# A change to a kernel

A Trainium2 kernel in raw Bass. Each change is traced through the code before it is run; then its result is given, and at the end why.

## The inputs

From the reference program:

~~~python
kernel_name = 'mk_macaron_d1_jaxref_r2_50e679'
~~~

The reference program's inputs, by name, type and shape:

~~~text
L0_attn_x: float32 [4, 4096, 512]
L0_attn_qkv_w: float32 [1536, 512]
L0_attn_qkv_b: float32 [1536]
L0_attn_rpb: float32 [16, 25]
L0_attn_proj_w: float32 [512, 512]
L0_attn_proj_b: float32 [512]
L0_ffn_weight: float32 [512, 512]
L0_ffn_bias: float32 [512]
~~~

## The kernel

This version passes the check below. Parts that the changes do not touch are left out, as marked.

~~~python
from contextlib import ExitStack
import concourse.bass as bass
from concourse import mybir
ALU = mybir.AluOpType
ACT = mybir.ActivationFunctionType
AX = mybir.AxisListType
F32 = mybir.dt.float32
F16 = mybir.dt.float16
BF16 = mybir.dt.bfloat16
F8 = mybir.dt.float8e4
I32 = mybir.dt.int32
RMAX = bass.bass_isa.ReduceOp.max
P = 128
C = 512
KC = C // P
BATCH, LENGTH = 4, 4096
TOKENS = BATCH * LENGTH
GROUP = 512
SUB = GROUP // P
GROUPS = TOKENS // GROUP
GROUPS_PER_BATCH = LENGTH // GROUP
BLOCK = 32
BLOCKS = SUB * C // BLOCK
FP6_MAX = 7.5
# ... lines 25 to 28 left out
CHUNK = 32
# ... lines 30 to 36 left out
LN_STEPS = 8
LN_UP = 2.0 ** 11
W_UP = 2.0 ** 14
P_UP = 2.0 ** 14
FP8_UP = 2.0 ** 6
TIE = 2.0 ** -27
PARTS = ((0, 0), (0, 1), (1, 0))
class Turn:
    def __init__(self, h, u, U=2):
        self.h, self.u, self.U = h, u, U
    def back(self, k):
        v = self.u - k
        return Turn(self.h + v // self.U, v % self.U, self.U)
# ... lines 50 to 52 left out
    def within(self, count):
        return not isinstance(self.h, int) or 0 <= self.n < count
def need(eng, sem, count):
    if not isinstance(count, int) or count > 0:
        eng.wait_ge(sem, count)
def take(eng, s):
    eng.sem_inc(s["passed"], 1)
def steps(eng, U, first, last, end, body):
    for h in range(first):
        for u in range(U):
            body(Turn(h, u, U))
    with eng.Fori(first, last) as h:
        for u in range(U):
            body(Turn(h, u, U))
    for n in range(U * last, end):
        body(Turn(n // U, n % U, U))
class Consts:
    pass
def setup(nc, ctx, wctx, k, ins, scratch):
    def keep(name, shape, dt, c=None):
        return (c or ctx).enter_context(nc.sbuf_tensor(name, shape, dt))
    k.ident = keep("ident", [P, P], F16)
# ... lines 75 to 80 stand in the diff
    k.qk_bias = keep("qk_bias", [P, 8], F32)
    k.sc = keep("sc", [P, 16], F32)
    k.tie = keep("tie", [P, 1], F32)
    k.minus_half = keep("minus_half", [P, SUB], F32)
    k.window_bias = keep("window_bias", [P, 3, KC, 2, WIN], F32)
    k.w_qkv = keep("w_qkv", [P, 2, KC, 3 * C], F16, wctx)
    k.D_FFN, k.S_KV, k.S_Q, k.D_S, k.D_PROJ = (k.sc[:, i:i + 1] for i in range(5))
    with ExitStack() as tmp:
        def sb(name, shape, dt):
            return tmp.enter_context(nc.sbuf_tensor(name, shape, dt))
        def sem(name):
            return tmp.enter_context(nc.semaphore(name))
# ... lines 93 to 96 left out
        brow = sb("brow", [1, C], F32)
        bhi = sb("bhi", [1, 3, C], BF16)
        am = sb("am", [P, BLOCKS], F32)
# ... lines 100 to 108 left out
        hi = sb("hi_w", [P, 5, KC, C], F16)
        lo = sb("lo_w", [P, 5, KC, C], F16)
# ... lines 111 to 114 left out
        s2 = sb("s2", [P, 8], F32)
# ... lines 116 to 119 left out
        t_hi = tmp.enter_context(nc.psum_tensor("t_hi_w", [P, 2, KC, C], F16))
        t_lo = tmp.enter_context(nc.psum_tensor("t_lo_w", [P, 2, KC, C], F16))
        in_ffn, in_qkv, in_proj = sem("in_ffn"), sem("in_qkv"), sem("in_proj")
        in_bias, in_rpb, in_rows = sem("in_bias"), sem("in_rpb"), sem("in_rows")
        padded, wb_spread = sem("padded"), sem("wb_spread")
        pool_step, dve_step, act_step = sem("pool_step"), sem("dve_step"), sem("act_step")
        rpb_zero, wb_masked, maxed = sem("rpb_zero"), sem("wb_masked"), sem("maxed")
        ident_done, zero_done = sem("ident_done"), sem("zero_done")
        div_done, near_done, ffn_done = sem("div_done"), sem("near_done"), sem("ffn_done")
        w_scaled, lo_ffn = sem("w_scaled"), sem("lo_ffn")
        local_max, scaled, hi_done, lo_done = sem("local_max"), sem("scaled"), sem("hi_done"), sem("lo_done")
        turned, out_hi, out_lo, rows_done = sem("turned_w"), sem("out_hi"), sem("out_lo"), sem("rows_done")
# ... lines 132 to 135 left out
        NM = len(matrices)
        with nc.Block() as block:
            @block.sync
            def _(sp):
                sp.dma_start(raw_ffn[:], ins["ffn_w"].rearrange("(o p) i -> p o i", p=P)).then_inc(in_ffn, 16)
                sp.dma_start(raw_qkv[:], ins["qkv_w"].rearrange("(o p) i -> p o i", p=P)).then_inc(in_qkv, 16)
                sp.dma_start(raw_proj[:], ins["proj_w"].rearrange("(o p) i -> p o i", p=P)).then_inc(in_proj, 16)
                with nc.allow_non_contiguous_dma("biases, once"):
                    sp.dma_start(qb[:], ins["qkv_b"].rearrange("(o p) -> p o", p=P)).then_inc(in_bias, 16)
                row = ins["qkv_b"].rearrange("(a n) -> a n", a=1)[:, 2 * C:3 * C]
# ... lines 146 to 152 stand in the diff
                        sp.dma_start(raw_rpb[q:q + 1, :, q:q + 2 * K - 1],
                                     ins["rpb"].rearrange("(a h) j -> a h j", a=1)).then_inc(in_rpb, 16)
                    sp.wait_ge(zero_done, 1)
                    for part in range(2):
                        for at in (0, NS + TOKENS):
                            sp.dma_start(scratch["k"][part, :, :, at:at + NS].rearrange("g p c -> p g c"),
                                         zeros[:, 0:KC * NS].rearrange("p (g c) -> p g c", g=KC)).then_inc(padded, 16)
                            sp.dma_start(scratch["v"][part, at:at + NS, :], zeros[0:NS, :]).then_inc(padded, 16)
                    sp.wait_ge(wb_masked, 1)
                    for h in range(HG):
# ... lines 163 to 166 left out
                for part in range(3):
                    sp.dma_start(k.bias_ffn[part:part + 1, :], bhi[:, part, :]).then_inc(in_rows, 16)
# ... lines 169 to 171 left out
            def _(pool):
                done = [0]
                def link(op):
                    done[0] += 1
                    op.then_inc(pool_step, 1)
                    pool.wait_ge(pool_step, done[0])
# ... lines 178 to 207 left out
            def _(dve):
                done = [0]
                def link(op):
                    done[0] += 1
                    op.then_inc(dve_step, 1)
                    dve.wait_ge(dve_step, done[0])
                bw = [P, BLOCKS, BLOCK]
# ... lines 215 to 246 left out
                for i, w in ((1, raw_qkv), (2, raw_proj)):
                    dve.tensor_reduce(out=mx[:, i:i + 1], in_=w[:].rearrange("p o i -> p (o i)"), axis=AX.X, op=ALU.max,
                                      apply_absolute_value=True)
                dve.tensor_reduce(out=mx[:, 3:4], in_=qb[:], axis=AX.X, op=ALU.max,
                                  apply_absolute_value=True).then_inc(local_max, 1)
# ... lines 252 to 258 left out
                ts = dve.tensor_scalar
                ts(s2[:, 0:4], inv[:], W_UP, None, ALU.mult).then_inc(scaled, 1)
# ... lines 261 to 267 left out
                dve.tensor_tensor(out=blocks(fw), in0=blocks(r_near[:]), in1=wsc[:].unsqueeze(2).to_broadcast(bw),
                                  op=ALU.mult).then_inc(ffn_done, 1)
                dve.wait_ge(hi_done, NM)
                dve.scalar_tensor_tensor(out=lo[:, NM - 1], in0=raw_ffn[:], scalar=s2[:, 0:1], in1=hi[:, NM - 1],
                                         op0=ALU.mult, op1=ALU.subtract).then_inc(lo_ffn, 1)
                dve.wait_ge(scaled, 1)
                ts(k.D_FFN, e2[:, 0:1], 0.5 / (W_UP * LN_UP), None, ALU.mult)
                link(ts(s2[:, 4:5], inv[:, 0:1], W_UP * LN_UP, None, ALU.mult))
                link(ts(s2[:, 5:6], s2[:, 3:4], float(HEAD_DIM) ** -0.5, None, ALU.mult))
                link(ts(s2[:, 7:8], e2[:, 3:4], 1.0 / W_UP, None, ALU.mult))
                link(dve.scalar_tensor_tensor(out=k.S_KV, in0=e2[:, 1:2], scalar=1.0 / (W_UP * LN_UP), in1=s2[:, 3:4],
                                              op0=ALU.mult, op1=ALU.mult))
                ts(k.S_Q, k.S_KV, float(HEAD_DIM) ** -0.5, None, ALU.mult)
                dve.tensor_tensor(out=k.D_S, in0=s2[:, 7:8], in1=s2[:, 7:8], op=ALU.mult)
                dve.scalar_tensor_tensor(out=k.D_PROJ, in0=e2[:, 2:3], scalar=1.0 / W_UP, in1=s2[:, 7:8],
                                         op0=ALU.mult, op1=ALU.mult)
# ... lines 284 to 290 stand in the diff
                        link(dve.tensor_tensor(out=brow[:], in0=brow[:], in1=bhi[:, part, :], op=ALU.subtract))
                dve.engine_nop().then_inc(rows_done, 1)
                dve.wait_ge(wb_spread, 3 * HG * 16)
                for e, variants in enumerate(((1, 0), (0, 0), (0, 2))):
                    for j, v in enumerate(variants):
                        dve.tensor_copy(k.window_bias[:, e, :, j, :], wb[:, v])
                for c, (w, i, dst) in enumerate(matrices):
                    dve.wait_ge(turned, 2 * c + 2)
                    dve.tensor_copy(dst[1], t_lo[:, c % 2]).then_inc(out_lo, 1)
            @block.scalar
            def _(act):
                act.wait_ge(div_done, 1)
                act.activation(q_near[:], y[:], ACT.Copy, scale=1.0 / FP8_UP, saturate=False).then_inc(near_done, 1)
                act.wait_ge(ident_done, 1)
                act.activation(q_low[:], y[:], ACT.Identity, bias=k.tie[:, 0:1], scale=1.0 / FP8_UP,
                               saturate=False).then_inc(near_done, 1)
                act.wait_ge(scaled, 1)
                for c, (w, i, dst) in enumerate(matrices):
                    if c < NM - 1:
                        act.activation(w, w, ACT.Copy, scale=s2[:, i:i + 1]).then_inc(w_scaled, 1)
                        act.wait_ge(w_scaled, c + 1)
                        act.copy(hi[:, c], w).then_inc(hi_done, 1)
                    else:
                        act.wait_ge(ffn_done, 1)
                        act.activation(hi[:, c], w, ACT.Copy, scale=s2[:, i:i + 1]).then_inc(hi_done, 1)
                for c, (w, i, dst) in enumerate(matrices):
                    act.wait_ge(turned, 2 * c + 1)
                    act.copy(dst[0], t_hi[:, c % 2]).then_inc(out_hi, 1)
            @block.tensor
            def _(pe):
                pe.wait_ge(ident_done, 1)
                for c in range(NM):
                    if c < NM - 1:
                        pe.wait_ge(lo_done, c + 1)
# ... lines 325 to 333 left out
def layer_norm_stats(pool, k, sems, t, mv, stat, up):
    ve, r, sq, rn, nb = (stat[:, i] for i in range(5))
    chain, count = sems["chain"], t.n * LN_STEPS
    def link(i, op):
        op.then_inc(chain, 1)
        pool.wait_ge(chain, count + i)
        take(pool, sems)
    tt, ts = pool.tensor_tensor, pool.tensor_scalar
    link(1, ts(ve, mv[:, :, 1], LN_EPS, None, ALU.add))
    link(2, tt(out=r, in0=ve, in1=k.minus_half[:], op=ALU.pow))
    link(3, tt(out=sq, in0=r, in1=r, op=ALU.mult))
    link(4, tt(out=sq, in0=sq, in1=ve, op=ALU.mult))
    link(5, ts(sq, sq, -0.5 * up, 1.5 * up, ALU.mult, ALU.add))
    link(6, tt(out=rn, in0=sq, in1=r, op=ALU.mult))
    link(7, tt(out=nb, in0=mv[:, :, 0], in1=rn, op=ALU.mult))
    link(8, ts(nb, nb, -1.0, None, ALU.mult))
def ffn_phase(nc, k, tag, src, dst):
    RING = 8
    src_v = src.rearrange("(t p s) c -> p t (s c)", p=P, s=SUB)
    dst_v = dst.rearrange("(t p s) c -> p t (s c)", p=P, s=SUB)
    W = SUB * C
    LAG_LN, LAG_Q, LAG_LO, LAG_T, LAG_MM, LAG_OUT = range(1, 7)
    with ExitStack() as ctx:
        def sb(name, shape, dt):
            return ctx.enter_context(nc.sbuf_tensor(tag + name, shape, dt))
        def sem(name):
            return ctx.enter_context(nc.semaphore(tag + name))
        xr = sb("x_ring", [P, RING * W], F32)
        xn = sb("xn", [P, 2, W], F32)
        q8 = sb("q8", [P, 2, W], F8)
        xd = sb("xd", [P, 2, W], F32)
        hi = sb("hi", [P, 2, W], F16)
        lo = sb("lo", [P, 2, W], F16)
        hi_t = sb("hi_t", [P, 2, KC, GROUP], F16)
        lo_t = sb("lo_t", [P, 2, KC, GROUP], F16)
        bst = sb("bst", [P, 2, SUB, 6], F32)
        mv = sb("mv", [P, 2, SUB, 2], F32)
        stat = sb("stat", [P, 2, 5, SUB], F32)
        am = sb("am", [P, 2, BLOCKS], F32)
        scale = sb("scale", [P, 2, BLOCKS], F32)
        scale_up = sb("scale_up", [P, 2, BLOCKS], F32)
        rscale = sb("rscale", [P, 2, BLOCKS], F32)
        t_hi = ctx.enter_context(nc.psum_tensor(tag + "t_hi", [P, KC, GROUP], F16))
        t_lo = ctx.enter_context(nc.psum_tensor(tag + "t_lo", [P, KC, GROUP], F16))
        acc = ctx.enter_context(nc.psum_tensor(tag + "acc", [P, SUB, C], F32))
        loaded = [sem(f"loaded{i}") for i in range(2)]
        stored = [sem(f"stored{i}") for i in range(2)]
# ... lines 381 to 386 left out
        blocks = lambda t: t.rearrange("p (b c) -> p b c", c=BLOCK)
        bw = [P, BLOCKS, BLOCK]
        def run(eng, body):
            steps(eng, 2, RING // 2 + 1, GROUPS // 2, GROUPS + LAG_OUT, body)
        with nc.Block() as block:
            @block.sync
            def _(sp):
                def body(t):
                    if t.within(GROUPS):
                        need(sp, s["averaged"], t.n - 1)
                        u = t.back(RING)
                        if u.within(GROUPS):
                            need(sp, stored[u.u], 16 * (u.h + 1))
                        sp.dma_start(xr[:, slot(t)], src_v[:, bass.ds(t.n, 1), :]).then_inc(loaded[t.u], 16)
                    u = t.back(LAG_OUT)
                    if u.within(GROUPS):
                        need(sp, s["summed"], SUB * (u.n + 1))
                        sp.dma_start(dst_v[:, bass.ds(u.n, 1), :], xr[:, slot(u)]).then_inc(stored[u.u], 16)
# ... lines 405 to 443 left out
                        dve.tensor_copy(lo_t[:, u.u], t_lo[:]).then_inc(s["lo_out"], 1)
# ... lines 445 to 454 left out
            def _(act):
                def body(t):
                    u = t.back(LAG_LN)
                    if u.within(GROUPS):
# ... lines 459 to 461 left out
                        for i in range(SUB):
                            op = act.activation(xn[:, u.u, i * C:(i + 1) * C], xr[:, sub_at(u, i)], ACT.Identity,
                                                bias=stat[:, u.u, 4, i:i + 1], scale=stat[:, u.u, 3, i:i + 1])
# ... lines 465 to 471 left out
                    if u.within(GROUPS):
                        need(act, s["divided"], u.n + 1)
                        take(act, s)
                        act.activation(q8[:, u.u], xn[:, u.u], ACT.Identity, bias=k.tie[:, 0:1], scale=1.0 / FP8_UP,
                                       saturate=False).then_inc(s["rounded"], 1)
# ... lines 477 to 481 left out
            def _(pool):
                def body(t):
                    u = t.back(LAG_Q)
                    if u.within(GROUPS):
                        need(pool, s["scales"], u.n + 1)
                        x = blocks(xn[:, u.u])
                        pool.tensor_tensor(out=x, in0=x, in1=rscale[:, u.u].unsqueeze(2).to_broadcast(bw),
                                           op=ALU.mult).then_inc(s["divided"], 1)
                    u = t.back(LAG_LO)
                    if u.within(GROUPS):
                        need(pool, s["hi_done"], u.n + 1)
                        need(pool, s["turned_lo"], u.n - 1)
                        pool.tensor_tensor(out=lo[:, u.u], in0=xd[:, u.u], in1=hi[:, u.u],
                                           op=ALU.subtract).then_inc(s["lo_done"], 1)
                    u = t
                    if u.within(GROUPS):
                        need(pool, s["averaged"], u.n + 1)
                        take(pool, s)
                        layer_norm_stats(pool, k, s, u, mv[:, u.u], stat[:, u.u], 1.0)
                run(pool, body)
            @block.tensor
            def _(pe):
                def body(t):
                    u = t.back(LAG_T)
                    if u.within(GROUPS):
                        for x, dst, ready, free, done in ((hi, t_hi, "hi_done", "hi_out", "turned_hi"),
# ... lines 508 to 514 left out
                            op.then_inc(s[done], 1)
                    u = t.back(LAG_MM)
                    if u.within(GROUPS):
                        need(pe, s["hi_out"], u.n + 1)
                        need(pe, s["lo_out"], u.n + 1)
                        for i in range(SUB):
                            need(pe, s["summed"], (u.n - 1) * SUB + i + 1)
                            for kc in range(KC):
                                for a, b in PARTS:
                                    pe.matmul(acc[:, i], (hi_t, lo_t)[a][:, u.u, kc, i * P:(i + 1) * P],
                                              k.w_ffn[:, b, kc, :], start=(kc == 0 and (a, b) == (0, 0)), stop=False)
# ... lines 526 to 714 stand in the diff
    dst_v = dst.rearrange("(n p) c -> p n c", p=P)
    UG = GROUP // P
    U = 2 * UG
    LAG_S, LAG_N, LAG_P, LAG_T, LAG_PV, LAG_C, LAG_OUT = range(1, 8)
    CHUNKS = P // CHUNK
    ROWS = PAIRS * KC * 2
    HALF = ROWS // PAIRS
    with ExitStack() as ctx:
        def sb(name, shape, dt):
            return ctx.enter_context(nc.sbuf_tensor("att_" + name, shape, dt))
        def ps(name, shape, dt):
            return ctx.enter_context(nc.psum_tensor("att_" + name, shape, dt))
        def sem(name):
            return ctx.enter_context(nc.semaphore("att_" + name))
# ... lines 729 to 739 left out
        ctx_f = sb("ctx", [P, 2, KC, P], F32)
        ctx_t = [sb(f"ctx_t_{part}", [P, 2, KC, P], F16) for part in ("hi", "lo")]
# ... lines 742 to 745 left out
        q_loaded = [sem(f"q_loaded{i}") for i in range(2)]
        k_loaded = [sem(f"k_loaded{i}") for i in range(2)]
        v_loaded = [sem(f"v_loaded{i}") for i in range(2)]
        x_loaded = [sem(f"x_loaded{i}") for i in range(2)]
        stored = [sem(f"stored{i}") for i in range(2)]
# ... lines 751 to 758 left out
        with nc.Block() as block:
            @block.sync
            def _(sp):
# ... lines 762 to 773 left out
                def body(t):
                    queries_and_keys(t)
                    u = t.back(1)
                    if u.within(GROUPS):
                        need(sp, s["weighted"], (u.n - 1) * UG)
                        sp.wait_ge(s["v_zero"], 2)
                        for part, at in ((0, 0), (0, WIN), (1, 0)):
                            rows = scratch["v"][part, bass.ds(u.n * GROUP, GROUP + 2 * NS), :]
                            windows = bass.AP(rows.tensor, rows.offset, [[C, WIN], [CHUNK * C, GROUP // CHUNK], [1, C]])
                            sp.dma_start(vals[at:at + WIN, u.u, :, part, :], windows).then_inc(v_loaded[u.u], 16)
                    u = t.back(3)
                    if u.within(GROUPS):
                        need(sp, s["summed"], (u.n + 1) * UG)
                        sp.dma_start(dst_v[:, bass.ds(u.n * UG, UG), :], x[:, u.u]).then_inc(stored[u.u], 16)
                    u = t.back(1)
                    if u.within(GROUPS):
                        need(sp, stored[u.u], 16 * u.h)
                        sp.dma_start(x[:, u.u], src_v[:, bass.ds(u.n * UG, UG), :]).then_inc(x_loaded[u.u], 16)
# ... lines 792 to 932 left out
            def _(pe):
# ... lines 934 to 950 left out
                def transposes(u, pair):
                    if pair == 0:
                        need(pe, s["p_lo"], u.n + 1)
                        need(pe, s["out_second"], u.n)
                    else:
                        need(pe, s["out_first"], u.n + 1)
                    for r in range(HALF):
                        op = pe.transpose(t_ps[:, r], prob[:, u.u % 2, pair * HALF + r], k.ident[:])
                    op.then_inc(s["turned"], 1)
# ... lines 960 to 982 left out
                def body(t):
                    w, v, o = t.back(LAG_T), t.back(LAG_PV), t.back(LAG_OUT)
                    if w.within(UNITS):
                        transposes(w, 0)
                    if o.within(UNITS):
                        project(o)
                    if w.within(UNITS):
                        transposes(w, 1)
                    if t.within(UNITS):
                        scores(t)
                    if v.within(UNITS):
                        weigh(v)
                run(pe, body)
def program(nc, x, qkv_w, qkv_b, rpb, proj_w, proj_b, ffn_w, ffn_b, out):
    x = x.rearrange("b l c -> (b l) c")
    out = out.rearrange("b l c -> (b l) c")
    x1 = nc.dram_tensor("x_after_ffn", [TOKENS, C], F32).ap()
    x2 = nc.dram_tensor("x_after_attention", [TOKENS, C], F32).ap()
    scratch = {
        "q": nc.dram_tensor("q_parts", [2, P, KC * TOKENS], F16).ap(),
        "k": nc.dram_tensor("k_parts", [2, KC, P, TOKENS + 2 * NS], F16).ap(),
        "v": nc.dram_tensor("v_parts", [2, TOKENS + 2 * NS, C], F16).ap(),
    }
    ins = dict(qkv_w=qkv_w, qkv_b=qkv_b, rpb=rpb, proj_w=proj_w, proj_b=proj_b, ffn_w=ffn_w, ffn_b=ffn_b)
    k = Consts()
# ... lines 1008 to 1017 stand in the diff
def kernel(**inputs):
    import numpy as np
    import concourse.bacc as bacc
    from concourse.bass_utils import run_bass_kernel_spmd
    nc = bacc.Bacc("TRN2", target_bir_lowering=False, num_devices=1)
    arrays, args = {}, []
    for name in _INS:
        a = np.ascontiguousarray(inputs[name])
        arrays[f"in_{name}"] = a
        args.append(nc.dram_tensor(f"in_{name}", a.shape, mybir.dt.from_np(a.dtype), kind="ExternalInput").ap())
    shape, dtype = _OUT
# ... lines 1029 to 1031 left out
~~~

## The check

Each version is built for the chip and then run in the instruction-level simulator with its race detector on. The run must end, and the outputs must be finite and agree with the reference within bounds. A version can fail by a data race, a semaphore race, a deadlock, NaN or inf, wrong values, a read of memory that it has not written, or a refusal by the build. The simulator fills memory that was never written with NaN and refuses most reads of bytes that still belong to an earlier tile.

## Change 1, to the kernel above

~~~diff
--- before.py
+++ after.py
@@ -75,6 +75,7 @@
     k.w_ffn = keep("w_ffn", [P, 2, KC, C], F16)
     k.w_proj = keep("w_proj", [P, 2, KC, C], F16)
     k.bias_ffn = keep("bias_ffn", [3, C], BF16)
+    k.half_bias = keep("half_bias", [P, C], F32)
     k.bias_proj = keep("bias_proj", [P, C], F32)
     k.ones = keep("ones", [3, P], BF16)
     k.v_bias = keep("v_bias", [P, C], F32)
@@ -146,7 +147,8 @@
                 sp.dma_start(k.v_bias[:], row.to_broadcast([P, C])).then_inc(in_bias, 16)
                 row = ins["proj_b"].rearrange("(a n) -> a n", a=1)
                 sp.dma_start(k.bias_proj[:], row.to_broadcast([P, C])).then_inc(in_bias, 16)
-                sp.dma_start(brow[:], ins["ffn_b"].rearrange("(a n) -> a n", a=1)).then_inc(in_bias, 16)
+                row = ins["ffn_b"].rearrange("(a n) -> a n", a=1)
+                sp.dma_start(k.half_bias[:], row.to_broadcast([P, C])).then_inc(in_bias, 16)
                 sp.wait_ge(rpb_zero, 1)
                 with nc.allow_non_contiguous_dma("relative position bias, once"):
                     for q in range(CHUNK):
@@ -284,7 +286,8 @@
                 ts(k.qk_bias[:, 0:KC], qb[:, 0:KC], s2[:, 5:6], None, ALU.mult)
                 ts(k.qk_bias[:, KC:2 * KC], qb[:, KC:2 * KC], s2[:, 3:4], None, ALU.mult)
                 ts(k.v_bias[:], k.v_bias[:], s2[:, 3:4], None, ALU.mult)
-                link(ts(brow[:], brow[:], s2[0:1, 4:5], None, ALU.mult))
+                link(ts(brow[:], k.half_bias[0:1, :], s2[0:1, 4:5], None, ALU.mult))
+                link(ts(k.half_bias[:], k.half_bias[:], 0.5, None, ALU.mult))
                 for part in range(3):
                     link(dve.tensor_copy(bhi[:, part, :], brow[:]))
                     if part < 2:
@@ -526,189 +529,305 @@
                             pe.matmul(acc[:, i], k.ones[:], k.bias_ffn[:], start=False,
                                       stop=True).then_inc(s["multiplied"], 1)
                 run(pe, body)
-def qkv_phase(nc, k, src, scratch):
-    src_v = src.rearrange("(n p) c -> p n c", p=P)
+def ffn_qkv_phase(nc, k, src, dst, scratch):
+    U = 4
     NB = 3 * KC
     RING = 4
     ACT_BLOCKS = 2 * KC
+    MID = NB - 2
     W = SUB * C
-    LEAD, TAIL = 3, 3
+    src_v = src.rearrange("(t s p) c -> p t s c", p=P, s=SUB)
+    dst_v = dst.rearrange("(t s p) c -> p t s c", p=P, s=SUB)
     with ExitStack() as ctx:
         def sb(name, shape, dt):
-            return ctx.enter_context(nc.sbuf_tensor("qkv_" + name, shape, dt))
+            return ctx.enter_context(nc.sbuf_tensor("fq_" + name, shape, dt))
         def sem(name):
-            return ctx.enter_context(nc.semaphore("qkv_" + name))
-        x = sb("x", [P, 2, SUB, C], F32)
-        xn = sb("xn", [P, 2, W], F32)
-        hi = sb("hi", [P, 2, W], F16)
-        lo = sb("lo", [P, 2, W], F16)
-        hi_t = sb("hi_t", [P, 2, KC, GROUP], F16)
-        lo_t = sb("lo_t", [P, 2, KC, GROUP], F16)
-        bst = sb("bst", [P, 2, SUB, 6], F32)
-        mv = sb("mv", [P, 2, SUB, 2], F32)
-        stat = sb("stat", [P, 2, 5, SUB], F32)
+            return ctx.enter_context(nc.semaphore("fq_" + name))
+        x = sb("x", [P, U, SUB, C], F32)
+        xn = sb("xn", [P, W], F32)
+        q8 = sb("q8", [P, W], F8)
+        xd = sb("xd", [P, W], F32)
+        yn = sb("yn", [P, W], F32)
+        hi, lo, hi_t, lo_t = (sb(n, [P, W], F16) for n in ("f_hi", "f_lo", "f_hi_t", "f_lo_t"))
+        y_hi, y_lo, y_hi_t, y_lo_t = (sb(n, [P, W], F16) for n in ("y_hi", "y_lo", "y_hi_t", "y_lo_t"))
+        bst, bst_y = (sb(n, [P, 2, SUB, 6], F32) for n in ("bst", "bst_y"))
+        mv, mv_y = (sb(n, [P, 2, SUB, 2], F32) for n in ("mv", "mv_y"))
+        stat, stat_y = (sb(n, [P, 2, 5, SUB], F32) for n in ("stat", "stat_y"))
+        am, scale, scale_up, rscale = (sb(n, [P, 2, BLOCKS], F32) for n in ("am", "scale", "scale_up", "rscale"))
         val = sb("val", [P, RING, C], F32)
-        out = [sb(f"out_{part}", [P, 2, NB, C], F16) for part in ("hi", "lo")]
-        t_hi = ctx.enter_context(nc.psum_tensor("qkv_t_hi", [P, KC, GROUP], F16))
-        t_lo = ctx.enter_context(nc.psum_tensor("qkv_t_lo", [P, KC, GROUP], F16))
-        acc = ctx.enter_context(nc.psum_tensor("qkv_acc", [P, RING, C], F32))
-        loaded = [sem(f"loaded{i}") for i in range(2)]
-        stored = [sem(f"stored{i}") for i in range(2)]
-        names = ("chain", "passed", "stats", "averaged", "ln_done", "hi_done", "lo_done", "turned_hi",
-                 "turned_lo", "hi_out", "lo_out", "multiplied", "qk_val", "v_val", "out_hi", "out_lo")
+        out = [sb(f"out_{part}", [P, NB, C], F16) for part in ("hi", "lo")]
+        t_hi = ctx.enter_context(nc.psum_tensor("fq_t_hi", [P, KC, GROUP], F16))
+        t_lo = ctx.enter_context(nc.psum_tensor("fq_t_lo", [P, KC, GROUP], F16))
+        acc = ctx.enter_context(nc.psum_tensor("fq_acc", [P, RING, C], F32))
+        loaded = [sem(f"loaded{i}") for i in range(U)]
+        stored = [sem(f"stored{i}") for i in range(U)]
+        out_stored = [sem(f"{n}_stored") for n in "qkv"]
+        names = ("chain", "passed", "stats", "averaged", "ln_done", "absmaxed", "floored", "scales", "divided", "rounded",
+                 "dequantised", "hi_done", "lo_done", "turned_hi", "turned_lo", "hi_out", "lo_out", "x_biased", "ffn_done",
+                 "summed", "y_chain", "y_stats", "y_averaged", "y_ln_done", "y_hi_done", "y_lo_done", "y_turned_hi",
+                 "y_turned_lo", "y_hi_out", "y_lo_out", "multiplied", "qk_val", "v_val", "out_hi", "out_lo")
         s = {n: sem(n) for n in names}
-        STORES = 6 * 16
+        ln_y = {"chain": s["y_chain"], "passed": s["passed"]}
+        blocks = lambda t: t.rearrange("p (b c) -> p b c", c=BLOCK)
+        flat = lambda t: t.rearrange("p s c -> p (s c)")
+        channels_first = lambda t: t[:].rearrange("p (g n) -> p g n", g=KC)
+        bw = [P, BLOCKS, BLOCK]
         def run(eng, body):
-            steps(eng, 2, LEAD, GROUPS // 2, GROUPS + TAIL, body)
-        def val_done(eng, u, b):
-            if b < ACT_BLOCKS:
-                need(eng, s["qk_val"], u.n * ACT_BLOCKS + b + 1)
-            else:
-                need(eng, s["v_val"], u.n * SUB + b - ACT_BLOCKS + 1)
+            steps(eng, U, 1, GROUPS // U, GROUPS + 3, body)
+        def place_free(eng, u, b):
+            if b % KC == 0:
+                need(eng, out_stored[b // KC], 2 * 16 * u.n)
         with nc.Block() as block:
             @block.sync
             def _(sp):
                 def body(t):
                     if t.within(GROUPS):
-                        need(sp, s["ln_done"], t.n - 1)
-                        sp.dma_start(x[:, t.u], src_v[:, bass.ds(t.n * SUB, SUB), :]).then_inc(loaded[t.u], 16)
+                        need(sp, stored[t.u], 16 * t.h)
+                        need(sp, s["y_ln_done"], t.n - U + 1)
+                        sp.dma_start(x[:, t.u], src_v[:, bass.ds(t.n, 1)].rearrange("p t s c -> p (t s) c")).then_inc(
+                            loaded[t.u], 16)
+                    u = t.back(2)
+                    if u.within(GROUPS):
+                        need(sp, s["summed"], SUB * (u.n + 1))
+                        sp.dma_start(dst_v[:, bass.ds(u.n, 1)].rearrange("p t s c -> p (t s) c"), x[:, u.u]).then_inc(
+                            stored[u.u], 16)
                     u = t.back(3)
                     if u.within(GROUPS):
                         need(sp, s["out_lo"], NB * u.n + KC)
                         for part in range(2):
                             sp.dma_start(scratch["q"][part, :, bass.ds(u.n * KC * GROUP, KC * GROUP)],
-                                         out[part][:, u.u, 0:KC, :].rearrange("p g c -> p (g c)")).then_inc(stored[u.u], 16)
+                                         out[part][:, 0:KC, :].rearrange("p g c -> p (g c)")).then_inc(out_stored[0], 16)
                         need(sp, s["out_lo"], NB * u.n + 2 * KC)
                         for part in range(2):
                             sp.dma_start(scratch["k"][part, :, :, bass.ds(u.n * GROUP + NS, GROUP)].rearrange("g p c -> p g c"),
-                                         out[part][:, u.u, KC:2 * KC, :]).then_inc(stored[u.u], 16)
+                                         out[part][:, KC:2 * KC, :]).then_inc(out_stored[1], 16)
                         need(sp, s["out_lo"], NB * (u.n + 1))
                         for part in range(2):
                             sp.dma_start(scratch["v"][part, bass.ds(u.n * GROUP + NS, GROUP), :].rearrange("(s p) c -> p s c", p=P),
-                                         out[part][:, u.u, 2 * KC:NB, :]).then_inc(stored[u.u], 16)
+                                         out[part][:, 2 * KC:NB, :]).then_inc(out_stored[2], 16)
                 run(sp, body)
-                for i in range(2):
-                    sp.wait_ge(stored[i], STORES * GROUPS // 2)
+                for i in range(U):
+                    sp.wait_ge(stored[i], 16 * GROUPS // U)
+                for i in range(3):
+                    sp.wait_ge(out_stored[i], 2 * 16 * GROUPS)
             @block.vector
             def _(dve):
-                def statistics(u):
-                    dve.wait_ge(loaded[u.u], 16 * (u.h + 1))
+                def statistics(u, part, mean, done, whole):
                     for i in range(SUB):
-                        op = dve.bn_stats(out=bst[:, u.u, i], in_=x[:, u.u, i])
-                    op.then_inc(s["stats"], 1)
-                    need(dve, s["stats"], u.n + 1)
+                        op = dve.bn_stats(out=part[:, u.u % 2, i], in_=x[:, u.u, i])
+                    op.then_inc(s[done], 1)
+                    need(dve, s[done], u.n + 1)
                     take(dve, s)
                     for i in range(SUB):
-                        op = dve.bn_aggr(out=mv[:, u.u, i], in_=bst[:, u.u, i])
-                    op.then_inc(s["averaged"], 1)
-                def body(t):
-                    u = t.back(2)
-                    if u.within(GROUPS):
-                        need(dve, s["turned_lo"], u.n + 1)
-                        need(dve, s["multiplied"], (u.n - 1) * NB)
-                        dve.tensor_copy(lo_t[:, u.u], t_lo[:]).then_inc(s["lo_out"], 1)
-                    u = t.back(3)
-                    if not u.within(GROUPS):
-                        if t.within(GROUPS):
-                            statistics(t)
-                        return
-                    need(dve, stored[u.u], STORES * u.h)
-                    for b in range(NB):
-                        if b == KC and t.within(GROUPS):
-                            statistics(t)
-                        if b >= ACT_BLOCKS:
-                            need(dve, s["multiplied"], u.n * NB + b + 1)
-                            need(dve, s["out_lo"], u.n * NB + b - RING + 1)
-                            need(dve, s["out_hi"], u.n * NB + b - RING + 1)
-                            dve.scalar_tensor_tensor(out=val[:, b % RING], in0=acc[:, b % RING], scalar=k.S_KV, in1=k.v_bias[:],
-                                                     op0=ALU.mult, op1=ALU.add).then_inc(s["v_val"], 1)
-                        need(dve, s["out_hi"], u.n * NB + b + 1)
-                        dve.tensor_tensor(out=out[1][:, u.u, b], in0=val[:, b % RING], in1=out[0][:, u.u, b],
-                                          op=ALU.subtract).then_inc(s["out_lo"], 1)
+                        op = dve.bn_aggr(out=mean[:, u.u % 2, i], in_=part[:, u.u % 2, i])
+                    op.then_inc(s[whole], 1)
+                def lo_of_block(u, b):
+                    place_free(dve, u, b)
+                    if b >= ACT_BLOCKS:
+                        need(dve, s["multiplied"], u.n * NB + b + 1)
+                        need(dve, s["out_lo"], u.n * NB + b - RING + 1)
+                        need(dve, s["out_hi"], u.n * NB + b - RING + 1)
+                        dve.scalar_tensor_tensor(out=val[:, b % RING], in0=acc[:, b % RING], scalar=k.S_KV, in1=k.v_bias[:],
+                                                 op0=ALU.mult, op1=ALU.add).then_inc(s["v_val"], 1)
+                    need(dve, s["out_hi"], u.n * NB + b + 1)
+                    dve.tensor_tensor(out=out[1][:, b], in0=val[:, b % RING], in1=out[0][:, b],
+                                      op=ALU.subtract).then_inc(s["out_lo"], 1)
+                def body(t):
+                    f, g = t.back(1), t.back(2)
+                    if g.within(GROUPS):
+                        need(dve, s["y_turned_lo"], g.n + 1)
+                        need(dve, s["multiplied"], g.n * NB)
+                        dve.tensor_copy(channels_first(y_lo_t), t_lo[:]).then_inc(s["y_lo_out"], 1)
+                    if t.within(GROUPS):
+                        dve.wait_ge(loaded[t.u], 16 * (t.h + 1))
+                        statistics(t, bst, mv, "stats", "averaged")
+                    if f.within(GROUPS):
+                        need(dve, s["x_biased"], f.n + 1)
+                        for i in range(SUB):
+                            need(dve, s["ffn_done"], f.n * SUB + i + 1)
+                            dve.scalar_tensor_tensor(out=x[:, f.u, i], in0=acc[:, i], scalar=k.D_FFN, in1=x[:, f.u, i],
+                                                     op0=ALU.mult, op1=ALU.add).then_inc(s["summed"], 1)
+                    if t.within(GROUPS):
+                        p = t.u % 2
+                        need(dve, s["ln_done"], t.n + 1)
+                        dve.tensor_reduce(out=am[:, p], in_=blocks(xn[:]), axis=AX.X, op=ALU.max,
+                                          apply_absolute_value=True).then_inc(s["absmaxed"], 1)
+                        need(dve, s["absmaxed"], t.n + 1)
+                        dve.tensor_scalar(scale[:, p], am[:, p], 1.0 / FP6_MAX, 1e-30, ALU.mult,
+                                          ALU.max).then_inc(s["floored"], 1)
+                        need(dve, s["floored"], t.n + 1)
+                        dve.tensor_scalar(scale_up[:, p], scale[:, p], LN_UP * FP8_UP, None, ALU.mult)
+                        dve.reciprocal(rscale[:, p], scale[:, p]).then_inc(s["scales"], 1)
+                    if f.within(GROUPS):
+                        need(dve, s["summed"], SUB * (f.n + 1))
+                        statistics(f, bst_y, mv_y, "y_stats", "y_averaged")
+                    if t.within(GROUPS):
+                        need(dve, s["rounded"], t.n + 1)
+                        need(dve, s["lo_done"], t.n)
+                        take(dve, s)
+                        dve.tensor_tensor(out=blocks(xd[:]), in0=blocks(q8[:]),
+                                          in1=scale_up[:, t.u % 2].unsqueeze(2).to_broadcast(bw),
+                                          op=ALU.mult).then_inc(s["dequantised"], 1)
+                    if g.within(GROUPS):
+                        for b in range(MID):
+                            lo_of_block(g, b)
+                    if t.within(GROUPS):
+                        need(dve, s["turned_lo"], t.n + 1)
+                        need(dve, s["ffn_done"], t.n * SUB)
+                        dve.tensor_copy(channels_first(lo_t), t_lo[:]).then_inc(s["lo_out"], 1)
+                    if g.within(GROUPS):
+                        for b in range(MID, NB):
+                            lo_of_block(g, b)
                 run(dve, body)
             @block.scalar
             def _(act):
-                def normalise(u):
-                    need(act, s["chain"], LN_STEPS * (u.n + 1))
-                    need(act, s["lo_done"], u.n - 1)
+                def hi_of_block(u, b):
+                    place_free(act, u, b)
+                    if b < ACT_BLOCKS:
+                        need(act, s["multiplied"], u.n * NB + b + 1)
+                        need(act, s["out_lo"], u.n * NB + b - RING + 1)
+                        act.activation(val[:, b % RING], acc[:, b % RING], ACT.Identity, bias=k.qk_bias[:, b:b + 1],
+                                       scale=(k.S_Q if b < KC else k.S_KV)).then_inc(s["qk_val"], 1)
+                        need(act, s["qk_val"], u.n * ACT_BLOCKS + b + 1)
+                    else:
+                        need(act, s["v_val"], u.n * SUB + b - ACT_BLOCKS + 1)
+                    act.copy(out[0][:, b], val[:, b % RING]).then_inc(s["out_hi"], 1)
+                def normalise(u, to, st, done):
                     for i in range(SUB):
-                        op = act.activation(xn[:, u.u, i * C:(i + 1) * C], x[:, u.u, i], ACT.Identity,
-                                            bias=stat[:, u.u, 4, i:i + 1], scale=stat[:, u.u, 3, i:i + 1])
-                    op.then_inc(s["ln_done"], 1)
-                    need(act, s["ln_done"], u.n + 1)
-                    need(act, s["turned_hi"], u.n - 1)
-                    act.copy(hi[:, u.u], xn[:, u.u]).then_inc(s["hi_done"], 1)
-                def body(t):
-                    u = t.back(2)
-                    if u.within(GROUPS):
-                        need(act, s["turned_hi"], u.n + 1)
-                        need(act, s["multiplied"], (u.n - 1) * NB)
-                        act.copy(hi_t[:, u.u], t_hi[:]).then_inc(s["hi_out"], 1)
-                    u = t.back(3)
-                    if not u.within(GROUPS):
-                        if t.back(1).within(GROUPS):
-                            normalise(t.back(1))
-                        return
-                    need(act, stored[u.u], STORES * u.h)
-                    for b in range(NB):
-                        if b == 1 and t.back(1).within(GROUPS):
-                            normalise(t.back(1))
-                        if b < ACT_BLOCKS:
-                            need(act, s["multiplied"], u.n * NB + b + 1)
-                            need(act, s["out_lo"], u.n * NB + b - RING + 1)
-                            act.activation(val[:, b % RING], acc[:, b % RING], ACT.Identity, bias=k.qk_bias[:, b:b + 1],
-                                           scale=(k.S_Q if b < KC else k.S_KV)).then_inc(s["qk_val"], 1)
-                        val_done(act, u, b)
-                        act.copy(out[0][:, u.u, b], val[:, b % RING]).then_inc(s["out_hi"], 1)
+                        op = act.activation(to[:, i * C:(i + 1) * C], x[:, u.u, i], ACT.Identity,
+                                            bias=st[:, u.u % 2, 4, i:i + 1], scale=st[:, u.u % 2, 3, i:i + 1])
+                    op.then_inc(s[done], 1)
+                def body(t):
+                    f, g = t.back(1), t.back(2)
+                    if g.within(GROUPS):
+                        need(act, s["y_turned_hi"], g.n + 1)
+                        need(act, s["multiplied"], g.n * NB)
+                        act.copy(channels_first(y_hi_t), t_hi[:]).then_inc(s["y_hi_out"], 1)
+                    if t.within(GROUPS):
+                        need(act, s["chain"], LN_STEPS * (t.n + 1))
+                        need(act, s["rounded"], t.n)
+                        normalise(t, xn, stat, "ln_done")
+                    if g.within(GROUPS):
+                        for b in range(2):
+                            hi_of_block(g, b)
+                    if t.within(GROUPS):
+                        need(act, s["divided"], t.n + 1)
+                        need(act, s["dequantised"], t.n)
+                        take(act, s)
+                        act.activation(q8[:], xn[:], ACT.Identity, bias=k.tie[:, 0:1], scale=1.0 / FP8_UP,
+                                       saturate=False).then_inc(s["rounded"], 1)
+                    if g.within(GROUPS):
+                        for b in range(2, 4):
+                            hi_of_block(g, b)
+                    if t.within(GROUPS):
+                        need(act, s["dequantised"], t.n + 1)
+                        need(act, s["turned_hi"], t.n)
+                        act.copy(hi[:], xd[:]).then_inc(s["hi_done"], 1)
+                    if f.within(GROUPS):
+                        need(act, s["y_chain"], LN_STEPS * (f.n + 1))
+                        need(act, s["y_lo_done"], f.n)
+                        normalise(f, yn, stat_y, "y_ln_done")
+                        need(act, s["y_ln_done"], f.n + 1)
+                        need(act, s["y_turned_hi"], f.n)
+                        act.copy(y_hi[:], yn[:]).then_inc(s["y_hi_done"], 1)
+                    if g.within(GROUPS):
+                        for b in range(4, MID):
+                            hi_of_block(g, b)
+                    if t.within(GROUPS):
+                        need(act, s["turned_hi"], t.n + 1)
+                        need(act, s["ffn_done"], t.n * SUB)
+                        act.copy(channels_first(hi_t), t_hi[:]).then_inc(s["hi_out"], 1)
+                    if g.within(GROUPS):
+                        for b in range(MID, NB):
+                            hi_of_block(g, b)
                 run(act, body)
             @block.gpsimd
             def _(pool):
                 def body(t):
-                    u = t.back(1)
-                    if u.within(GROUPS):
-                        need(pool, s["hi_done"], u.n + 1)
-                        need(pool, s["turned_lo"], u.n - 1)
-                        pool.tensor_tensor(out=lo[:, u.u], in0=xn[:, u.u], in1=hi[:, u.u],
-                                           op=ALU.subtract).then_inc(s["lo_done"], 1)
+                    f = t.back(1)
                     if t.within(GROUPS):
                         need(pool, s["averaged"], t.n + 1)
                         take(pool, s)
-                        layer_norm_stats(pool, k, s, t, mv[:, t.u], stat[:, t.u], LN_UP)
+                        layer_norm_stats(pool, k, s, t, mv[:, t.u % 2], stat[:, t.u % 2], 1.0)
+                        need(pool, s["ln_done"], t.n + 1)
+                        pool.tensor_tensor(out=x[:, t.u], in0=x[:, t.u], in1=k.half_bias[:].unsqueeze(1).to_broadcast([P, SUB, C]),
+                                           op=ALU.add).then_inc(s["x_biased"], 1)
+                        need(pool, s["scales"], t.n + 1)
+                        pool.tensor_tensor(out=blocks(xn[:]), in0=blocks(xn[:]),
+                                           in1=rscale[:, t.u % 2].unsqueeze(2).to_broadcast(bw),
+                                           op=ALU.mult).then_inc(s["divided"], 1)
+                    if f.within(GROUPS):
+                        need(pool, s["y_averaged"], f.n + 1)
+                        take(pool, s)
+                        layer_norm_stats(pool, k, ln_y, f, mv_y[:, f.u % 2], stat_y[:, f.u % 2], LN_UP)
+                    if t.within(GROUPS):
+                        need(pool, s["hi_done"], t.n + 1)
+                        need(pool, s["turned_lo"], t.n)
+                        pool.tensor_tensor(out=lo[:], in0=xd[:], in1=hi[:], op=ALU.subtract).then_inc(s["lo_done"], 1)
+                    if f.within(GROUPS):
+                        need(pool, s["y_hi_done"], f.n + 1)
+                        need(pool, s["y_turned_lo"], f.n)
+                        pool.tensor_tensor(out=y_lo[:], in0=yn[:], in1=y_hi[:], op=ALU.subtract).then_inc(s["y_lo_done"], 1)
                 run(pool, body)
             @block.tensor
             def _(pe):
-                def body(t):
-                    u = t.back(2)
-                    if u.within(GROUPS):
-                        for x_, dst, ready, free, done in ((hi, t_hi, "hi_done", "hi_out", "turned_hi"),
-                                                           (lo, t_lo, "lo_done", "lo_out", "turned_lo")):
-                            need(pe, s[ready], u.n + 1)
-                            need(pe, s[free], u.n)
+                def transposes(parts):
+                    for part, bank, ready, free, done in parts:
+                        need(pe, *ready)
+                        need(pe, *free)
+                        for kc in range(KC):
+                            for i in range(SUB):
+                                op = pe.transpose(bank[:, kc, i * P:(i + 1) * P], part[:, i * C + kc * P:i * C + (kc + 1) * P],
+                                                  k.ident[:])
+                        op.then_inc(s[done], 1)
+                def qkv(u, b):
+                    n = u.back(-1)
+                    if b >= RING:
+                        need(pe, s["qk_val"], u.n * ACT_BLOCKS + b - RING + 1)
+                    elif n.within(GROUPS):
+                        need(pe, s["summed"], n.n * SUB + b + 1)
+                    else:
+                        need(pe, s["v_val"], (u.n - 1) * SUB + b + 1)
+                    for kc in range(KC):
+                        for a, c in PARTS:
+                            if b < ACT_BLOCKS:
+                                w = k.w_qkv[:, a, kc, b * P:(b + 1) * P]
+                                m = (y_hi_t, y_lo_t)[c][:, kc * GROUP:(kc + 1) * GROUP]
+                            else:
+                                at = kc * GROUP + (b - ACT_BLOCKS) * P
+                                w = (y_hi_t, y_lo_t)[a][:, at:at + P]
+                                m = k.w_qkv[:, c, kc, 2 * C:3 * C]
+                            op = pe.matmul(acc[:, b % RING], w, m, start=(kc == 0 and (a, c) == (0, 0)),
+                                           stop=(kc == KC - 1 and (a, c) == PARTS[-1]))
+                    op.then_inc(s["multiplied"], 1)
+                def body(t):
+                    f, g = t.back(1), t.back(2)
+                    if g.within(GROUPS):
+                        n = g.n + 2 if f.within(GROUPS) else GROUPS
+                        transposes(((y_hi, t_hi, (s["y_hi_done"], g.n + 1), (s["hi_out"], n), "y_turned_hi"),
+                                    (y_lo, t_lo, (s["y_lo_done"], g.n + 1), (s["lo_out"], n), "y_turned_lo")))
+                    if f.within(GROUPS):
+                        need(pe, s["hi_out"], f.n + 1)
+                        need(pe, s["lo_out"], f.n + 1)
+                        for i in range(SUB):
+                            need(pe, s["v_val"], (f.n - 2) * SUB + i + 1)
+                            need(pe, s["summed"], (f.n - 1) * SUB + i + 1)
                             for kc in range(KC):
-                                for i in range(SUB):
-                                    op = pe.transpose(dst[:, kc, i * P:(i + 1) * P],
-                                                      x_[:, u.u, i * C + kc * P:i * C + (kc + 1) * P], k.ident[:])
-                            op.then_inc(s[done], 1)
-                    u = t.back(3)
-                    if u.within(GROUPS):
-                        need(pe, s["hi_out"], u.n + 1)
-                        need(pe, s["lo_out"], u.n + 1)
-                        x_t = (hi_t, lo_t)
-                        for b in range(NB):
-                            if b < RING:
-                                need(pe, s["v_val"], (u.n - 1) * SUB + b + 1)
-                            else:
-                                need(pe, s["qk_val"], u.n * ACT_BLOCKS + b - RING + 1)
-                            for kc in range(KC):
-                                for a, c in PARTS:
-                                    if b < ACT_BLOCKS:
-                                        w, m = k.w_qkv[:, a, kc, b * P:(b + 1) * P], x_t[c][:, u.u, kc, :]
-                                    else:
-                                        i = b - ACT_BLOCKS
-                                        w, m = x_t[a][:, u.u, kc, i * P:(i + 1) * P], k.w_qkv[:, c, kc, 2 * C:3 * C]
-                                    op = pe.matmul(acc[:, b % RING], w, m, start=(kc == 0 and (a, c) == (0, 0)),
-                                                   stop=(kc == KC - 1 and (a, c) == PARTS[-1]))
-                            op.then_inc(s["multiplied"], 1)
+                                for a, b in PARTS:
+                                    at = kc * GROUP + i * P
+                                    op = pe.matmul(acc[:, i], (hi_t, lo_t)[a][:, at:at + P], k.w_ffn[:, b, kc, :],
+                                                   start=(kc == 0 and (a, b) == (0, 0)),
+                                                   stop=(kc == KC - 1 and (a, b) == PARTS[-1]))
+                            op.then_inc(s["ffn_done"], 1)
+                    if g.within(GROUPS):
+                        for b in range(MID):
+                            qkv(g, b)
+                    if t.within(GROUPS):
+                        transposes(((hi, t_hi, (s["hi_done"], t.n + 1), (s["y_hi_out"], t.n - 1), "turned_hi"),
+                                    (lo, t_lo, (s["lo_done"], t.n + 1), (s["y_lo_out"], t.n - 1), "turned_lo")))
+                    if g.within(GROUPS):
+                        for b in range(MID, NB):
+                            qkv(g, b)
                 run(pe, body)
 def attention_phase(nc, k, src, dst, scratch):
     src_v = src.rearrange("(n p) c -> p n c", p=P)
@@ -1008,10 +1127,9 @@
     with ExitStack() as ctx:
         with ExitStack() as wctx:
             setup(nc, ctx, wctx, k, ins, scratch)
-            ffn_phase(nc, k, "ffn1_", x, x1)
-            qkv_phase(nc, k, x1, scratch)
+            ffn_qkv_phase(nc, k, x, x1, scratch)
         attention_phase(nc, k, x1, x2, scratch)
-        ffn_phase(nc, k, "ffn2_", x2, out)
+        ffn_phase(nc, k, "ffn_", x2, out)
 _INS = ["L0_attn_x", "L0_attn_qkv_w", "L0_attn_qkv_b", "L0_attn_rpb", "L0_attn_proj_w", "L0_attn_proj_b",
         "L0_ffn_weight", "L0_ffn_bias"]
 _OUT = ((BATCH, LENGTH, C), "float32")
~~~

### Trace

1. Hunks in order.
 - `k.half_bias` [P, C] F32 is added (2 KiB per partition).
 - The `ffn_b` DMA now broadcasts into `half_bias`, still on `in_bias`.
 - `brow` is computed from `half_bias[0:1]`, then `half_bias` is halved in place.
 - `qkv_phase` becomes `ffn_qkv_phase`: U=4 turns; x four deep; xn, xd, yn, hi/lo and transposed tiles single; out single. PSUM holds t_hi, t_lo and acc, now shared by FFN and QKV. There are about 46 semaphores, y_* ones included.
 - `program` calls the fused phase once, then attention, then `ffn_phase`.

2. Setup. Four DMAs increment `in_bias` both before and after (qb, v_bias, bias_proj, ffn_b), so its total stays 64. The wait on it is left out. `link(ts(brow...` waits for completion before `link(ts(k.half_bias...` overwrites its source. The FFN bias term was ffn_b·inv·W_UP·LN_UP times D_FFN, which carries 0.5, so 0.5·ffn_b added directly is the same value if e2 inverts inv. This closes.

3. Space. PSUM: t_hi is 4·512·2 = 4096 B (2 banks), t_lo 2 banks, acc 8192 B (4 banks), giving exactly 8. SBUF for the phase: x 32768, xn, xd and yn 24576, q8 2048, eight F16 tiles 32768, val 8192, out 24576, small ones about 2.9 KiB. That is about 125 KiB, beside about 48 KiB of constants plus window_bias, whose WIN is left out. The old QKV phase held about the same. No refusal shows.

4. Loop. GROUPS=32: n=0..3 static, h=1..7 in `Fori` (n=4..31), then 32..34. In the loop back(3) gives n≥1 and every count is non-negative. `u.back(-1)` from g gives g+1=f. U is even, so `u % 2` equals n%2.

5. x ring and DMA. Load t waits for `stored[t.u]` 16·h and `y_ln_done` t-3, that is, group t-4 stored and normalised. At t=4 these are 16 and 1. The DVE reads for the y statistics precede `y_ln_done` through `y_averaged` and `y_chain`. Is `x` biased too early? Pool waits for `ln_done` t+1, after both reads. Each `loaded[i]` has one load in flight. Closed.

6. out tiles. `place_free` waits for `out_stored[b // KC]` ≥ 32·g on both ACT and DVE. The next stores need `out_lo` of blocks written only after those waits, so no later DMA can fill the count.

7. FFN single buffers. xn is rewritten after `rounded` t, which implies absmax and division are done. xd waits for `lo_done` t, hi for `turned_hi` t, and lo for `turned_lo` t. hi_t and lo_t wait for `ffn_done` 4t. `stat` is reused after pool's wait on `ln_done` of the previous group, and `stat_y` after `y_hi_done`. Closed.

8. PSUM transposes. The y transposes for g wait for `hi_out` and `lo_out` g+2; those for x at t wait for `y_hi_out` and `y_lo_out` t-1. At t=1 the latter count is 0; does group 1 overwrite group 0's t_hi unread? The FFN of f=0 earlier in that body waits for `hi_out` 1 and `lo_out` 1. At t=33, n=GROUPS gives 32. Closed.

9. acc. FFN f slot i waits for `v_val` (f-2)·4+i+1, which is the last QKV user, group g-1, and for `summed`. QKV b<4 waits for `summed` f·4+b+1; b≥4 waits for `qk_val` of b-4. Closed.

10. y_hi_t and y_lo_t. ACT writes the first: `act.copy(channels_first(y_hi_t), t_hi[:]).then_inc(s["y_hi_out"], 1)`. DVE writes the second and increments `y_lo_out`. PE reads both: `m = (y_hi_t, y_lo_t)[c][:, kc * GROUP:(kc + 1) * GROUP]`. Which wait puts the write of group g before the read? The FFN side has `need(pe, s["hi_out"], f.n + 1)`. The removed QKV phase had the same pair before its blocks. In the new `qkv` the only waits are `qk_val`, `summed` and `v_val`. `y_hi_out` is awaited only as the free count of `transposes` for t, which follows `for b in range(MID)`.

11. Could another chain cover it? Take t=2, g=0, f=1, b=0: PE waits for `summed` ≥ 5.
 - y_lo_t: DVE issues its copy at the top of body t=2, before the `summed` operations, on one in-order engine (the Trainium skill's PSUM page calls the ScalarE and VectorE queues strict FIFO). `summed` 5 therefore covers it.
 - y_hi_t: `summed` 5 needs DVE to have passed `y_turned_lo` 1, `loaded[2]`, `x_biased` 2 and `ffn_done` 5. `x_biased` 2 comes from pool turn 1, after `ln_done` 2 from ACT turn 1. `ffn_done` 5 comes from PE, after `hi_out` 2 from ACT turn 1. `loaded[2]` comes from SP, with no ACT wait of turn 2 behind it.
 - Every ACT increment reached belongs to turn 1, and the y_hi_t copy is the first ACT operation of turn 2. Nothing after it feeds PE before b=0.

12. Other blocks and turns. b=4 waits for `qk_val` 1, which ACT issues after the copy, so b≥4 is ordered; b=0..3 are not. A middle turn, t=10, g=8: b=0 waits for `summed` 37, and the chain again ends at ACT turn 9; DVE's last `out_hi` wait on group 7 also precedes the copy. Last, t=33, g=31: b=0 takes `need(pe, s["v_val"], (u.n - 1) * SUB + b + 1)`, a count of DVE turn 32, again before ACT's copy. The read is unordered in every group.

13. Would timing hide it in values? At t=2 PE runs the y_lo transposes and 48 FFN matmuls after raising `y_turned_hi`, while ACT needs one PSUM copy of 2048 elements. The copy will normally land first, so the numbers may be right. The skill's overview says engines run in parallel and synchronise only through semaphores, so the order is still absent.

14. Deadlock. PE b=0 waits for DVE `summed`, which waits for PE's FFN, which is issued earlier. ACT b=0,1 then `rounded` feed DVE, whose lo blocks free val for ACT b≥4. Transposes of t need `hi_done`, before ACT's b=4. No cycle, and SP's stores lag by completed turns.

15. Weighing. Space, counters, banks and progress close. The lost pair of waits is covered for y_lo_t by DVE order, but nothing covers y_hi_t for blocks 0 to 3. The forecast is a race between ACT's write and PE's read of `f"y_hi_t"`, first at g=0, present on every schedule.

Verdict before the run: it fails with a data race (chance of passing: 5 in 100).

### Result

The version failed with a data race.

~~~text
RaceCondition: Single-core race (core 0)
READ(fq_y_hi_t) without proper synchronization with prior op WRITE(fq_y_hi_t) which is Activation instruction #36, but this READ is only synchronized with Activation instructions through #35.
Prior Instruction I-1794 : ACT TensorCopy wait:S[fq_y_turned_hi]>=1 out=[dt.float16@fq_y_hi_t_set:[[2048, 128], [1, 2048]]] in=[dt.float16@fq_t_hi_set:[[2048, 128], [1, 2048]]]  update:S[fq_y_hi_out]++1
Current Instruction I-3453 :  PE Matmult wait:S[fq_summed]>=5 out=[dt.float32@fq_acc_set:[[2048, 128], [1, 512]]] in=[dt.float16@fq_y_hi_t_set:[[2048, 128], [1, 512]], dt.float16@w_qkv_set:[[12288, 128], [1, 128]]] start_tensor_calc=True stop_tensor_calc=False tile_size=(128, 128) tile_position=(0, 0) 
~~~

## Trying a fix

Steps 10 to 12 found this fault: the READ is PE's block 0 of group 0, waiting only for `fq_summed` 5, which reaches Activation #35. Activation #36 is the copy raising `fq_y_hi_out` to 1. PE needs that count, and its `y_lo_out` counterpart, before block 0.

~~~diff
--- before.py
+++ after.py
@@ -821,4 +821,6 @@
                             op.then_inc(s["ffn_done"], 1)
                     if g.within(GROUPS):
+                        need(pe, s["y_hi_out"], g.n + 1)
+                        need(pe, s["y_lo_out"], g.n + 1)
                         for b in range(MID):
                             qkv(g, b)
~~~

Both copies of group g increment their semaphore once, so g.n + 1 orders each before the first block's reads, and later blocks follow in PE order. Each copy needs only this turn's y transposes and the previous group's `multiplied`, both issued earlier by PE, so no cycle appears. The other buffers recount cleanly. What remains is a second fault in left-out lines or in values, hidden because the run stopped at group 0. Chance of passing: 88 in 100.

The patched version passed the check.

The run confirms that no race, deadlock or wrong value remains under the check; the patched version was not run on a chip. The patch cures the fault and gives up only PE's early start of group g's first blocks. The `y_lo_out` line was not tested alone. "needs only this turn's y transposes" is too narrow: each copy also queues behind its own engine's preceding turn.

## Why change 1 failed

The deciding rule is the skill's overview: engines run in parallel and synchronise only through semaphores. The removed `qkv_phase` kept it with `need(pe, s["hi_out"], u.n + 1)` and `need(pe, s["lo_out"], u.n + 1)` before its blocks.

By that rule a chip is exposed too: blocks 0 to 3 read `y_hi_t` as the moving operand, so a late copy would give PE stale activations. This was not run on a chip.

The trace in hindsight. Steps 10 to 12 decided it and hold for `y_hi_t`. Step 15's "covered for y_lo_t by DVE order" fails at the last group. There block 0 waits for `v_val` 121, which DVE raises in turn 32, while DVE copies group 31's `y_lo_t` at the top of turn 33. Blocks 4 to 7 wait for `qk_val` of blocks 0 to 3, which need `out_lo` 372 at most, a count also reached in turn 32. So blocks 0 to 7 of group 31 had no order with that copy, and the `y_lo_out` wait supplies it. The failing run stopped at group 0 and could not show this.

Step 13's "will normally land first" is a timing guess, not run.

The patched version supports the no-refusal and no-deadlock findings of steps 3 and 14 in the simulator. It also passed with the waits before the x load as step 5 read them. Step 2's `in_bias` wait and step 3's window_bias size rested on left-out lines.

To carry over. When phases are fused and one engine reads a tile that another writes, check that each read is ordered after that write, by a wait on the write's own semaphore or by a traced chain through a later increment. A semaphore awaited later, only to free the PSUM bank, does not order the earlier reads. Trace the chain again for the last turns, where a wait may take another branch.
